# A change to a kernel

A Trainium2 kernel in raw Bass. Each change is traced through the code before it is run; then its result is given, and at the end why.

## The inputs

The reference program's inputs, by name, type and shape:

~~~text
L0_attn_x: float32 [2, 1024, 1024]
L0_attn_wq_a: float32 [256, 1024]
L0_attn_q_a_ln_w: float32 [256]
L0_attn_wq_b: float32 [4096, 256]
L0_attn_wkv_a: float32 [128, 1024]
L0_attn_kv_a_ln_w: float32 [64]
L0_attn_wkv_b: float32 [6144, 64]
L0_attn_wo: float32 [1024, 4096]
L0_ffn_weight: float32 [1024, 1024]
L0_ffn_bias: float32 [1024]
L0_ffn_lora_A: float32 [3, 16, 1024]
L0_ffn_lora_B: float32 [3, 1024, 16]
L0_ffn_lora_start_indices: int32 [4]
~~~

## The kernel

This version passes the check below. Parts that the changes do not touch are left out, as marked.

~~~python
import itertools
from contextlib import ExitStack
import numpy as np
import concourse.bass as bass
from concourse import mybir
ALU = mybir.AluOpType
ACT = mybir.ActivationFunctionType
AX_X = mybir.AxisListType.X
F32 = mybir.dt.float32
F32R = mybir.dt.float32r
BF16 = mybir.dt.bfloat16
I32 = mybir.dt.int32
P = 128
BANK = 512
B, S, D = 2, 1024, 1024
T = B * S
NT = T // P
DT = D // P
H = 32
PAIRS = H // 2
NOPE, ROPE, VD = 64, 64, 128
QHD = NOPE + ROPE
KVR = 64
QR = 256
QRT = QR // P
LAT = QR + KVR + ROPE
RANK = 16
ADAPTERS = 3
STARTS = 4
GATED = 32 * ADAPTERS
QT = S // P
CHUNK = 512
MSCALE = 0.1 * 1.0 * float(np.log(128.0)) + 1.0
SCALE = QHD ** -0.5 * MSCALE * MSCALE
LN_EPS = 1e-5
RMS_EPS = 1e-6
MASKED = -3.0e38
LARGEST = 3.4e38
HI, LO = 0, 1
PASSES = ((HI, HI), (LO, HI), (HI, LO))
class Ctx:
    def __init__(self, nc, stack):
        self.nc, self.stack = nc, stack
    def sb(self, name, shape, dt=F32):
        return self.stack.enter_context(self.nc.sbuf_tensor(name, shape, dt))
    def ps(self, name, shape, dt=F32):
        return self.stack.enter_context(self.nc.psum_tensor(name, shape, dt))
    def sem(self, name):
        return self.stack.enter_context(self.nc.semaphore(name))
def steady(eng, body, steps, lead, lag=0, start=None):
    first = 4
    rounds = (steps - lead) // 2
    for n in range(-lead if start is None else start, first):
        body(n, n % 2, lambda m, n=n: 0 <= n + m < steps)
    with eng.Fori(first // 2, rounds) as r:
        for j in range(2):
            body(r * 2 + j, j, lambda m: True)
    for n in range(2 * rounds, steps + lag):
        body(n, n % 2, lambda m, n=n: 0 <= n + m < steps)
def later(n, least):
    return not isinstance(n, int) or n >= least
# ... lines 62 to 67 left out
        def _(pool):
            nc.gpsimd.memset(k.ident[:], 0.0).then_inc(cleared, 1)
            nc.gpsimd.memset(k.eps_ln[:], LN_EPS)
            nc.gpsimd.memset(k.eps_rms[:], RMS_EPS)
            pool.wait_ge(cleared, 1)
            nc.gpsimd.affine_select(out=k.ident[:], in_=k.ident[:], compare_op=ALU.not_equal, fill=1.0, base=0,
                                    pattern=[[-1, P]], channel_multiplier=1).then_inc(made, 1)
            pool.wait_ge(made, 1)
# ... lines 76 to 130 left out
def loads_of(n, j):
    return (n - j) * 8 + 16
SLOTS = 4
PIECES = B * DT
AHEAD = DT + 2
def ffn_steps(eng, step):
    def has(n):
        return lambda m: n + m < NT
    step(1, 1, 0, range(DT, AHEAD), has(1))
    for n in range(2, NT // 2):
        step(n, n % 2, 0, range(n + DT, n + DT + 1), has(n))
    with eng.Fori(NT // 4, NT // 2 - 2) as r:
        for j in range(2):
            step(r * 2 + j, j, 1, (), lambda m: True)
    for n in range(NT - 4, NT):
        step(n, n % 2, 1, (), has(n))
def ffn_phase(nc, tag, k, src_d, dst_d, bias_d, sum_d, w_d=None, adapters=None):
    with ExitStack() as stack:
# ... lines 149 to 186 left out
        def _(sp):
            def load_x(m, jm):
                sp.dma_start(f.xt[:, jm, :], src_d[bass.ds(m * P, P), :]).then_inc(f.x_in[jm], 16)
            def load_w(i):
                src = sum_d[i * P:(i + 1) * P, :] if w_d is None else w_d[:, (i % DT) * D:(i % DT + 1) * D]
                sp.dma_start(w_in[:, i % SLOTS, :], src).then_inc(w_loaded[i % SLOTS], 16)
            def renew(i):
                if w_d is not None:
                    sp.wait_ge(summed, i + 1)
                    sp.dma_start(sum_d[i * P:(i + 1) * P, :], w_in[:, i % SLOTS, :]).then_inc(w_stored[i % SLOTS], 16)
                i = i - 1
                if 0 <= i < PIECES - SLOTS:
                    sp.wait_ge(w_lo[i % 2], i // 2 + 1)
                    if w_d is not None:
                        sp.wait_ge(w_stored[i % SLOTS], 16 * (i // SLOTS + 1))
                    load_w(i + SLOTS)
            load_x(0, 0)
            if w_d is not None:
                a_d, b_d, starts_d = adapters
                sp.dma_start(starts[:], starts_d.rearrange("(a n) -> a n", a=1).to_broadcast([GATED, STARTS])).then_inc(starts_in, 16)
                sp.dma_start(lora_a[:], a_d[:, :]).then_inc(a_in, 16)
                sp.dma_start(lora_b[:], b_d[:, :]).then_inc(b_in, 16)
            load_w(0)
            load_x(1, 1)
            sp.dma_start(bias_half[:], bias_d.rearrange("(a n) -> a n", a=1).to_broadcast([P, D])).then_inc(bias_in, 16)
            for i in range(1, SLOTS):
                load_w(i)
            for i in range(DT):
                renew(i)
                if i in (1, 2):
                    sp.wait_ge(f.normed, i)
                    sp.wait_ge(with_bias, i)
                    load_x(i + 1, (i + 1) % 2)
            def step(n, j, b, pieces, has):
                if not later(n, 2):
                    sp.wait_ge(result, 2)
                    sp.dma_start(dst_d[0:P, :], xo[:, 0, :]).then_inc(stored[0], 16)
                if has(3):
                    sp.wait_ge(f.normed, n + 2)
                    sp.wait_ge(with_bias, n + 2)
                    load_x(n + 3, (j + 1) % 2)
                for i in pieces:
                    renew(i)
                sp.wait_ge(result, n * 2 + 2)
                sp.dma_start(dst_d[bass.ds(n * P, P), :], xo[:, j, :]).then_inc(stored[j], 16)
            ffn_steps(sp, step)
            for j in range(2):
                sp.wait_ge(stored[j], 16 * NT // 2)
            if w_d is not None:
                for j in range(SLOTS):
                    sp.wait_ge(w_stored[j], 16 * PIECES // SLOTS)
        @block.gpsimd
        def _(pool):
            def add_bias(n, j):
                pool.wait_ge(f.x_in[j], loads_of(n, j))
                if later(n, 2):
                    pool.wait_ge(stored[j], (n - j) * 8)
                nc.gpsimd.tensor_tensor(xo[:, j, :], f.xt[:, j, :], bias_half[:], ALU.add).then_inc(with_bias, 1)
            def pieces_low(pieces):
                for i in pieces:
                    if i % 2 == 0:
                        pool.wait_ge(w_hi, i + 1)
                        low(nc.gpsimd, i)
            if w_d is not None:
                for a in range(ADAPTERS):
                    nc.gpsimd.memset(wanted[32 * a:32 * a + 32, :], float(a + 2)).then_inc(numbered, 1)
            pieces_low([0])
            pool.wait_ge(halved, 1)
            add_bias(0, 0)
            pieces_low([2])
            add_bias(1, 1)
            pieces_low(range(4, DT))
            def step(n, j, b, pieces, has):
                pieces_low(pieces)
                if has(1):
                    add_bias(n + 1, (j + 1) % 2)
            ffn_steps(pool, step)
        @block.scalar
        def _(act):
            def pieces_hi(pieces):
                for i in pieces:
                    piece_ready(act, i)
                    nc.scalar.activation(weff[:, i // DT, HI, i % DT, :], w_in[:, i % SLOTS, :], ACT.Copy).then_inc(w_hi, 1)
            f.root_of(nc, act, k.eps_ln[:], 0, 0)
            pieces_hi([0])
            f.root_of(nc, act, k.eps_ln[:], 1, 1)
            for n in range(2):
                f.split_hi(nc, act, n, n, product, 2)
            for i in range(1, DT):
                pieces_hi([i])
                if i in (4, 5):
                    f.root_of(nc, act, k.eps_ln[:], i - 2, i % 2)
            def step(n, j, b, pieces, has):
                if has(1):
                    f.split_hi(nc, act, n + 1, (j + 1) % 2, product, 2)
                pieces_hi(pieces)
                if has(2) and later(n, 2):
                    f.root_of(nc, act, k.eps_ln[:], n + 2, j)
            ffn_steps(act, step)
        @block.tensor
        def _(pe):
            def outer_products(i):
                if w_d is None:
                    return
                if i >= 1:
                    pe.wait_ge(summed, i)
                else:
                    pe.wait_ge(b_in, 16)
                if i % DT == 0:
                    pe.wait_ge(gate, i // DT + 1)
                for half in range(2):
                    ins = nc.tensor.matmul(ps_w[:, half, :], gated[:, i // DT, (i % DT) * P:(i % DT + 1) * P],
                                           lora_b[:, half * BANK:(half + 1) * BANK], start=True, stop=True)
                ins.then_inc(outer, 1)
            f.turn(nc, pe, k.ident, 0, 0)
            outer_products(0)
            outer_products(1)
            f.turn(nc, pe, k.ident, 1, 1)
            for i in range(DT):
                if i + 2 <= DT:
                    outer_products(i + 2)
                pe.wait_ge(w_hi, i + 1)
                pe.wait_ge(w_lo[i % 2], i // 2 + 1)
                for tile in range(2):
                    pe.wait_ge(f.lo, tile * 2 + 2)
                    for half in range(2):
                        for n, (a, m) in enumerate(PASSES):
                            ins = nc.tensor.matmul(psy[:, tile, half, :], f.xT[:, tile, a, i, :],
                                                   weff[:, 0, m, i, half * BANK:(half + 1) * BANK],
                                                   start=(i == 0 and n == 0), stop=(i == DT - 1 and n == 2))
                        if i == DT - 1:
                            ins.then_inc(product, 1)
            def step(n, j, b, pieces, has):
                if has(1):
                    f.turn(nc, pe, k.ident, n + 1, (j + 1) % 2)
                for i in pieces:
                    if i > DT:
                        outer_products(i)
                if later(n, 2):
                    pe.wait_ge(f.lo, n * 2 + 2)
                    pe.wait_ge(result, n * 2 - 2)
                    if b == 1:
                        pe.wait_ge(w_lo[0], PIECES // 2)
                        pe.wait_ge(w_lo[1], PIECES // 2)
                    for half in range(2):
                        for i, (a, m) in enumerate(PASSES):
                            for dt in range(DT):
                                ins = nc.tensor.matmul(psy[:, j, half, :], f.xT[:, j, a, dt, :],
                                                       weff[:, b, m, dt, half * BANK:(half + 1) * BANK],
                                                       start=(i == 0 and dt == 0), stop=(i == 2 and dt == DT - 1))
                        ins.then_inc(product, 1)
            ffn_steps(pe, step)
        @block.vector
        def _(dve):
            def make_pieces(pieces):
                for i in pieces:
                    if w_d is not None:
                        dve.wait_ge(w_loaded[i % SLOTS], 16 * (i // SLOTS + 1))
                        dve.wait_ge(outer, i + 1)
                        nc.vector.tensor_tensor(w_in[:, i % SLOTS, :], ps_w[:].rearrange("p a n -> p (a n)"),
                                                w_in[:, i % SLOTS, :], ALU.add).then_inc(summed, 1)
                    if i % 2 == 1:
                        dve.wait_ge(w_hi, i + 1)
                        low(nc.vector, i)
            def choose():
                links = itertools.count(1)
                def link(ins):
                    ins.then_inc(chain, 1)
                    dve.wait_ge(chain, next(links))
                dve.wait_ge(starts_in, 16)
                dve.wait_ge(numbered, ADAPTERS)
                link(nc.vector.tensor_copy(startf[:], starts[:]))
                for b in range(B):
                    link(nc.vector.tensor_scalar(hit[:, b, :], startf[:], float(b), None, ALU.is_le))
                    link(nc.vector.reduce_sum(count[:, b:b + 1], hit[:, b, :], AX_X))
                    link(nc.vector.tensor_scalar(chosen[:, b:b + 1], count[:, b:b + 1], wanted[:, 0:1], None, ALU.is_equal))
            def gate_of(b):
                dve.wait_ge(a_in, 16)
                nc.vector.tensor_scalar(gated[:, b, :], lora_a[:], chosen[:, b:b + 1], None, ALU.mult).then_inc(gate, 1)
            def results(n, j):
                dve.wait_ge(with_bias, n + 1)
                for half in range(2):
                    dve.wait_ge(product, n * 2 + half + 1)
                    w = slice(half * BANK, (half + 1) * BANK)
                    nc.vector.scalar_tensor_tensor(out=xo[:, j, w], in0=psy[:, j, half, :], scalar=0.5,
                                                         in1=xo[:, j, w], op0=ALU.mult, op1=ALU.add).then_inc(result, 1)
            if w_d is not None:
                choose()
            f.stats_of(nc, dve, 0, 0, loads_of(0, 0))
            f.normalise(nc, dve, 0, 0)
            if w_d is not None:
                gate_of(0)
            make_pieces([0])
            f.stats_of(nc, dve, 1, 1, loads_of(1, 1))
            f.split_lo(nc, dve, 0, 0)
            f.normalise(nc, dve, 1, 1)
            make_pieces([1])
            f.split_lo(nc, dve, 1, 1)
            if w_d is not None:
                gate_of(1)
            dve.wait_ge(bias_in, 16)
            nc.vector.tensor_scalar(bias_half[:], bias_half[:], 0.5, None, ALU.mult).then_inc(halved, 1)
            for i in range(2, DT):
                make_pieces([i])
                if i in (3, 4):
                    f.stats_of(nc, dve, i - 1, (i - 1) % 2, loads_of(i - 1, (i - 1) % 2))
                if i in (5, 6):
                    dve.wait_ge(f.turned, 2 * (i - 4))
                    f.normalise(nc, dve, i - 3, (i - 3) % 2)
            def step(n, j, b, pieces, has):
                if not later(n, 2):
                    results(0, 0)
                if has(1):
                    f.split_lo(nc, dve, n + 1, (j + 1) % 2)
                make_pieces(pieces)
                if has(2) and later(n, 2):
                    f.stats_of(nc, dve, n + 2, j, loads_of(n + 2, j))
                    dve.wait_ge(f.turned, n * 2 + 2)
                    f.normalise(nc, dve, n + 2, j)
                results(n, j)
            ffn_steps(dve, step)
def latents_phase(nc, k, src_d, args, ahead, v_d):
    wa_d, lnw_d, cos_d, sin_d = args
    wa_v = wa_d.rearrange("p (a n) -> p a n", a=DT)
    tag = "l_"
    with ExitStack() as stack:
        c = Ctx(nc, stack)
        f = Front(c, tag)
        wa_in = c.sb("wa_in", [P, DT, LAT])
        wa = c.sb("wa", [P, 2, DT, LAT], F32R)
        lnw = c.sb("lnw", [P, QR + KVR])
        cos = c.sb("l_cos", [P, NT, ROPE])
        sin = c.sb("l_sin", [P, NT, ROPE])
        squares = c.sb("squares", [P, 2, QR + KVR])
        ss = c.sb("ss", [P, 2, 2])
        rms = c.sb("rms", [P, 2, 2])
        inv = c.sb("l_invs", [P, 2, 2])
        lat = c.sb("lat", [P, 2, LAT])
        rot = c.sb("rot", [P, 2, 2, ROPE])
        shift = c.sb("l_shift", [P, 2, 1])
        shifted = c.sem("l_shifted")
        psl = c.ps("psl", [P, 2, BANK])
        ps2 = c.ps("ps2", [P, 2, BANK])
        w_loaded = [c.sem(f"l_w_loaded{g}") for g in range(4)]
        w_hi, w_lo = c.sem("l_w_hi"), c.sem("l_w_lo")
        small_in, scaled = c.sem("l_small_in"), c.sem("l_scaled")
        mask_cleared, mask_made = c.sem("mask_cleared"), c.sem("mask_made")
        product, rooted, inverted = c.sem("l_product"), c.sem("l_rooted"), c.sem("l_inverted")
        squared = c.sem("l_squared")
        partial, latent = c.sem("l_partial"), c.sem("l_latent")
        turned2, hi2, lo2 = c.sem("l_turned2"), c.sem("l_hi2"), c.sem("l_lo2")
        block = stack.enter_context(nc.Block())
        @block.sync
        def _(sp):
            for m in range(2):
                sp.dma_start(f.xt[:, m, :], src_d[m * P:(m + 1) * P, :]).then_inc(f.x_in[m], 16)
                for g in (2 * m, 2 * m + 1):
                    sp.dma_start(wa_in[:, 2 * g:2 * g + 2, :], wa_v[:, 2 * g:2 * g + 2, :]).then_inc(w_loaded[g], 16)
            sp.dma_start(lnw[:], lnw_d.rearrange("(a n) -> a n", a=1).to_broadcast([P, QR + KVR])).then_inc(small_in, 16)
            sp.dma_start(cos[:], cos_d.rearrange("(t p) n -> p t n", p=P)).then_inc(small_in, 16)
            sp.dma_start(sin[:], sin_d.rearrange("(t p) n -> p t n", p=P)).then_inc(small_in, 16)
            def step(n, j, has):
                if has(2):
                    sp.wait_ge(f.normed, n + 1)
                    sp.dma_start(f.xt[:, j, :], src_d[bass.ds((n + 2) * P, P), :]).then_inc(f.x_in[j], 16)
                if has(-1):
                    sp.wait_ge(latent, n)
                    sp.dma_start(v_d[bass.ds((n - 1) * P, P), :], lat[:, (j + 1) % 2, QR:QR + KVR]).then_inc(k.v_stored[(j + 1) % 2], 16)
            steady(sp, step, NT, 2, 1, start=0)
            wn_d, wpe_d, cosT_d, sinT_d = ahead
            sp.dma_start(k.wn[:].rearrange("p e n -> p (e n)"), wn_d[0]).then_inc(k.wn_in, 16)
            sp.dma_start(k.wpe[:].rearrange("p e r n -> p (e r n)"), wpe_d[0]).then_inc(k.wn_in, 16)
            sp.dma_start(k.cosT[KVR:P, :], cosT_d[KVR:P, :]).then_inc(k.tab_in, 16)
            half = ROPE // 2
            for x in (0, half):
                sp.dma_start(k.sinT[KVR + x:KVR + x + half, :], sinT_d[KVR + half - x:KVR + ROPE - x, :]).then_inc(k.tab_in, 16)
        @block.gpsimd
        def _(pool):
            for g in range(4):
                pool.wait_ge(w_hi, g + 1)
                nc.gpsimd.tensor_tensor(wa[:, LO, 2 * g:2 * g + 2, :], wa_in[:, 2 * g:2 * g + 2, :],
                                        wa[:, HI, 2 * g:2 * g + 2, :].bitcast(F32), ALU.subtract).then_inc(w_lo, 1)
            nc.gpsimd.memset(k.mask[:], 0.0).then_inc(mask_cleared, 1)
            pool.wait_ge(mask_cleared, 1)
            diagonal = k.mask[:, S - P:S]
            nc.gpsimd.affine_select(out=diagonal, in_=diagonal, compare_op=ALU.is_ge, fill=MASKED, base=0,
                                    pattern=[[-1, P]], channel_multiplier=1).then_inc(mask_made, 1)
            pool.wait_ge(mask_made, 1)
        @block.scalar
        def _(act):
            def weights_hi(g):
                act.wait_ge(w_loaded[g], 16)
                nc.scalar.activation(wa[:, HI, 2 * g:2 * g + 2, :], wa_in[:, 2 * g:2 * g + 2, :], ACT.Copy).then_inc(w_hi, 1)
            def step(n, j, has):
                if not later(n, -1):
                    for g in ((0, 1), (2, 3))[n + 3]:
                        weights_hi(g)
                jm = (j + 1) % 2
                if has(0):
                    act.wait_ge(product, n + 1)
                    if later(n, 2):
                        act.wait_ge(inverted, n - 1)
                        act.wait_ge(squared, n - 1)
                    nc.scalar.activation(squares[:, j, 0:QR], psl[:, j, 0:QR], ACT.Square,
                                         accum_out=ss[:, j, 0:1])
                    nc.scalar.activation(squares[:, j, QR:QR + KVR], psl[:, j, QR:QR + KVR], ACT.Square,
                                         accum_out=ss[:, j, 1:2]).then_inc(squared, 1)
                    act.wait_ge(squared, n + 1)
                    nc.scalar.activation(rms[:, j, 0:1], ss[:, j, 0:1], ACT.Sqrt, bias=k.eps_rms[:], scale=1.0 / QR)
                    nc.scalar.activation(rms[:, j, 1:2], ss[:, j, 1:2], ACT.Sqrt, bias=k.eps_rms[:], scale=1.0 / KVR).then_inc(rooted, 1)
                if has(3):
                    f.root_of(nc, act, k.eps_ln[:], n + 3, jm)
                if has(2):
                    f.split_hi(nc, act, n + 2, j, product, 1)
                if has(-1):
                    m = n - 1
                    act.wait_ge(turned2, n)
                    nc.scalar.activation(k.qnT[:, HI, :, bass.ds(m * P, P)], ps2[:, jm, 0:QR].rearrange("p (r n) -> p r n", r=QRT), ACT.Copy)
                    nc.scalar.activation(k.keyT[:, HI, bass.ds(m * P, P)], ps2[:, jm, QR:LAT], ACT.Copy).then_inc(hi2, 1)
                if has(3):
                    if later(n, -1):
                        act.wait_ge(f.turned, n * 2 + 4)
                    act.wait_ge(shifted, n + 4)
                    nc.scalar.activation(f.xn[:, jm, :], f.xt[:, jm, :], ACT.Identity, bias=shift[:, jm, :],
                                         scale=f.rstd[:, jm, :]).then_inc(f.normed, 1)
            steady(act, step, NT, 3, 1)
        @block.tensor
        def _(pe):
            def step(n, j, has):
                if has(1):
                    f.turn(nc, pe, k.ident, n + 1, (j + 1) % 2)
                if has(0):
                    if not later(n, 1):
                        pe.wait_ge(w_hi, 4)
                    pe.wait_ge(f.lo, n * 2 + 2)
                    if later(n, 2):
                        pe.wait_ge(latent, n - 1)
                    for i, (a, m) in enumerate(PASSES):
                        if m == LO and not later(n, 1):
                            pe.wait_ge(w_lo, 4)
                        for dt in range(DT):
                            ins = nc.tensor.matmul(psl[:, j, 0:LAT], f.xT[:, j, a, dt, :], wa[:, m, dt, :],
                                                   start=(i == 0 and dt == 0), stop=(i == 2 and dt == DT - 1))
                    ins.then_inc(product, 1)
                if has(-1):
                    jm = (j + 1) % 2
                    pe.wait_ge(latent, n)
                    if later(n, 3):
                        pe.wait_ge(lo2, n - 2)
                    for r in range(LAT // P):
                        ins = nc.tensor.transpose(ps2[:, jm, r * P:(r + 1) * P], lat[:, jm, r * P:(r + 1) * P], k.ident[:])
                    ins.then_inc(turned2, 1)
            steady(pe, step, NT, 2, 1)
        @block.vector
        def _(dve):
            def step(n, j, has):
                jm = (j + 1) % 2
                if has(3):
                    f.stats_of(nc, dve, n + 3, jm, loads_of(n + 3, jm))
                if not later(n, 1) and n == 0:
                    dve.wait_ge(small_in, 48)
                    nc.vector.tensor_scalar(lnw[:, 0:QR], lnw[:, 0:QR], SCALE, None, ALU.mult).then_inc(scaled, 1)
                    dve.wait_ge(scaled, 1)
                if has(0):
                    dve.wait_ge(rooted, n + 1)
                    nc.vector.reciprocal(inv[:, j, :], rms[:, j, :]).then_inc(inverted, 1)
                    pe_cols = psl[:, j, QR + KVR:LAT]
                    half = ROPE // 2
                    if later(n, 2):
                        dve.wait_ge(turned2, n - 1)
                        dve.wait_ge(k.v_stored[j], loads_of(n - 2, j))
                    nc.vector.tensor_tensor(rot[:, j, 0, :], pe_cols, cos[:, bass.ds(n, 1), :].rearrange("p a n -> p (a n)"), ALU.mult)
                    nc.vector.tensor_tensor(rot[:, j, 1, 0:half], pe_cols[:, half:ROPE],
                                            sin[:, bass.ds(n, 1), 0:half].rearrange("p a n -> p (a n)"), ALU.mult)
                    nc.vector.tensor_tensor(rot[:, j, 1, half:ROPE], pe_cols[:, 0:half],
                                            sin[:, bass.ds(n, 1), half:ROPE].rearrange("p a n -> p (a n)"), ALU.mult).then_inc(partial, 1)
                    dve.wait_ge(inverted, n + 1)
                    nc.vector.scalar_tensor_tensor(out=lat[:, j, 0:QR], in0=psl[:, j, 0:QR], scalar=inv[:, j, 0:1],
                                                   in1=lnw[:, 0:QR], op0=ALU.mult, op1=ALU.mult)
                    nc.vector.scalar_tensor_tensor(out=lat[:, j, QR:QR + KVR], in0=psl[:, j, QR:QR + KVR], scalar=inv[:, j, 1:2],
                                                   in1=lnw[:, QR:QR + KVR], op0=ALU.mult, op1=ALU.mult)
                    dve.wait_ge(partial, n + 1)
                    nc.vector.tensor_tensor(lat[:, j, QR + KVR:LAT], rot[:, j, 0, :], rot[:, j, 1, :], ALU.add).then_inc(latent, 1)
                if has(3):
                    if later(n, -1):
                        dve.wait_ge(f.normed, n + 2)
                    f.invert(nc, dve, n + 3, jm)
                    dve.wait_ge(f.inv, n + 4)
                    nc.vector.tensor_scalar(shift[:, jm, :], f.mv[:, jm, 0:1], f.rstd[:, jm, :], -1.0, ALU.mult, ALU.mult).then_inc(shifted, 1)
                if has(2):
                    f.split_lo(nc, dve, n + 2, j)
                if has(-1):
                    m = n - 1
                    dve.wait_ge(hi2, n)
                    nc.vector.tensor_tensor(k.qnT[:, LO, :, bass.ds(m * P, P)], ps2[:, jm, 0:QR].rearrange("p (r n) -> p r n", r=QRT),
                                            k.qnT[:, HI, :, bass.ds(m * P, P)].bitcast(F32), ALU.subtract)
                    nc.vector.tensor_tensor(k.keyT[:, LO, bass.ds(m * P, P)], ps2[:, jm, QR:LAT],
                                            k.keyT[:, HI, bass.ds(m * P, P)].bitcast(F32), ALU.subtract).then_inc(lo2, 1)
            steady(dve, step, NT, 3, 1)
TILES = 2 * QT
RING = 8
BLOCKS = P // 32
PE_STEP = ("S8-1 F0-1 S9-1 F1-1 Q0+0 S10-1 S11-1 Q1+0 S12-1 S13-1 W0-1 S14-1 S15-1 Q2+0 Q3+0 S0+0 S1+0 S2+0 S3+0 S4+0 "
           "S5+0 S6+0 S7+0 V0-1 V1-1 V2-1 V3-1 V4-1 V5-1 V6-1 V7-1")
ACT_STEP = ("F0-1 F1-1 E8-1 Q0+0 E9-1 E10-1 Q1+0 E11-1 W0-1 H0+0 E12-1 E13-1 H1+0 E14-1 E15-1 Q2+0 Q3+0 E0+0 E1+0 E2+0 "
            "E3+0 E4+0 E5+0 E6+0 H2+0 E7+0 H3+0 O0-1 O1-1 O2-1 O3-1")
DVE_STEP = ("M15-1 T12-1 T13-1 M0+0 T14-1 M1+0 M2+0 M3+0 T15-1 M4+0 M5+0 T0+0 R1-1 T1+0 T2+0 M6+0 T3+0 M7+0 T4+0 T5+0 "
            "T6+0 R0+0 T7+0 O0-1 M8+0 O1-1 F0+0 M9+0 O2-1 T8+0 F1+0 M10+0 M11+0 T9+0 O3-1 M12+0 M13+0 T10+0 T11+0 "
            "M14+0")
POOL_STEP = ("B2+0 B3+0 A0+1 A1+1 B0+1 B1+1 P0-1 P1-1 A2+1 A3+1")
SP_STEP = ("X1-1 Y0-1 Y1-1 K0+0 L0+0 X0+0 Z0+0")
def parse(table):
    return [(job[0], int(job[1:-2]), int(job[-2:])) for job in table.split()]
def bank_of(job, n):
    return {"Q": n, "F": n, "W": 2}[job]
def banks_of(job, n):
    return range(4) if job == "V" else [bank_of(job, n)] if job in "QFW" else []
class Round:
    def __init__(self, it, first=False, last=False):
        self.it, self.first, self.last = it, first, last
    def absent(self, job, s):
        if job == "F" or job == "K":
            return s % 2 == 0 or (self.last and s > 0)
        return job == "L" and (s % 2 == 1 or self.last)
    def jobs(self, table):
        for step in range(-1 if self.first else 0, 4 if self.last else 2):
            for job, n, shift in parse(table):
                s = step + shift
                if not self.absent(job, s) and not (self.first and s < 0) and not (self.last and s > 1) \
                        and (shift > 0 or step >= 0) and (shift < 0 or step < 2):
                    yield job, n, s
    def bank_users(self, table):
        if self.first:
            earlier = [("F", 0, -1), ("F", 1, -1)]
        else:
            earlier = [(job, n, s - 2) for job, n, s in Round(0).jobs(table)]
        latest = {bank: job for job in earlier for bank in banks_of(job[0], job[1])}
        for job, n, s in self.jobs(table):
            opens = job != "V" or n == 0
            yield (job, n, s), [(bank, *latest[bank]) for bank in banks_of(job, n) if opens and bank in latest]
            for bank in banks_of(job, n):
                latest[bank] = job, n, s
def rounds(eng, body):
    body(Round(0, first=True))
    with eng.Fori(1, PAIRS - 1) as it:
        body(Round(it))
    body(Round(PAIRS - 1, last=True))
def attention_phase(nc, k, args, oT_d, rinv_d, wvo_d, v_d):
    wn_d, wpe_d, wv_d, wo_d = args
    with ExitStack() as stack:
        c = Ctx(nc, stack)
        wn, wpe, cosT, sinT, wn_in, tab_in = k.wn, k.wpe, k.cosT, k.sinT, k.wn_in, k.tab_in
        wv = c.sb("wv", [P, 2, KVR])
        wo = c.sb("wo", [P, 2, D])
        wvo = c.sb("wvo", [P, BANK])
        wq = c.sb("wq", [P, 2, 2, QRT, QHD], F32R)
        q = c.sb("q", [P, 2, 2, S], F32R)
        prob = c.sb("prob", [P, RING, S])
        pT = c.sb("pT", [P, 2, QT, S])
        val = c.sb("val", [P, B, BLOCKS, QT, KVR])
        negmax = c.sb("negmax", [P, 8])
        rowsum = c.sb("rowsum", [P, 32])
        rinv = c.sb("rinv", [P, 32])
        rinvT = c.sb("rinvT", [P, 4, 32])
        psS = c.ps("psS", [P, 2, 2 * BANK])
        psV = c.ps("psV", [P, 4, BANK])
        wo_in, v_in = c.sem("wo_in"), [c.sem(f"v_in{b}") for b in range(B)]
        scored, maxed, allowed, exped, turned = c.sem("scored"), c.sem("maxed"), c.sem("allowed"), c.sem("exped"), c.sem("p_turned")
        zeroed, recip, r_turned = c.sem("zeroed"), c.sem("recip"), c.sem("r_turned")
        r_stored, r_loaded = c.sem("r_stored"), [c.sem(f"r_loaded{ch}") for ch in range(2)]
        valued, copied, evicted, scaled = c.sem("valued"), c.sem("copied"), c.sem("evicted"), c.sem("scaled")
        o_stored = [c.sem(f"o_stored{ch}") for ch in range(2)]
        q_done, q_copied, rope_parts, roped = c.sem("q_done"), c.sem("q_copied"), c.sem("rope_parts"), c.sem("roped")
        q_hi, q_lo = c.sem("q_hi"), c.sem("q_lo")
        f_done, f_hi, f_split = c.sem("f_done"), c.sem("f_hi"), c.sem("f_split")
        w_done, w_copied, w_stored = c.sem("w_done"), c.sem("w_copied"), c.sem("w_stored")
        block = stack.enter_context(nc.Block())
        def spare(e, t0, t1):
            return pT[:, e, t0:t1, CHUNK:S]
# ... lines 666 to 677 left out
        def column(n, s):
            return 2 * QT * (s % 2) + n // 8 * QT + n % 2 * 4 + n // 2 % 4
        def folds(it, n, s):
            return 2 * (it + (s + 1) // 2) + n + 1
        def upper(bank):
            return (cosT, sinT)[bank // 2][0:KVR, bank % 2 * BANK:(bank % 2 + 1) * BANK]
# ... lines 684 to 686 left out
        def _(sp):
            def load_fold(pair):
                sp.dma_start(wn[:], wn_d[bass.ds(pair, 1), :, :].rearrange("a p n -> (a p) n").rearrange("p (e n) -> p e n", e=2)).then_inc(wn_in, 16)
                sp.dma_start(wpe[:].rearrange("p e r n -> p (e r n)"), wpe_d[bass.ds(pair, 1), :, :].rearrange("a p n -> (a p) n")).then_inc(wn_in, 16)
            def load_out(pair):
                sp.dma_start(wv[:].rearrange("p e n -> p (e n)"), wv_d[bass.ds(pair, 1), :, :].rearrange("a p n -> (a p) n")).then_inc(wo_in, 16)
                sp.dma_start(wo[:].rearrange("p e n -> p (e n)"), wo_d[bass.ds(pair, 1), :, :].rearrange("a p n -> (a p) n")).then_inc(wo_in, 16)
            load_out(0)
            for j in range(2):
                sp.wait_ge(k.v_stored[j], 8 * NT)
            for b in range(B):
                for i in range(BLOCKS):
                    rows = v_d[b * S:(b + 1) * S, :].rearrange("(m a c) v -> c a m v", a=BLOCKS, c=32)
                    for a in range(BLOCKS):
                        sp.dma_start(val[32 * i:32 * i + 32, b, a, :, :], rows[:, a, :, :]).then_inc(v_in[b], 16)
            def turn_scales(it, ch, s):
                step, x = it * 2 + s, 2 * QT * (s % 2) + QT * ch
                rows = rinv_d[bass.ds(step, 1), ch * S:(ch + 1) * S].rearrange("a (c q) -> (a c) q", q=P)
                sp.wait_ge(r_turned, step * 2 + ch + 1)
                for g in range(BLOCKS):
                    if g == BLOCKS - 1 and later(step, 1):
                        sp.wait_ge(scaled, step * 2 + ch - 1)
                    sp.dma_start(rows[:, 32 * g:32 * g + 32], rinvT[32 * g + x:32 * g + x + QT, x // QT, :]).then_inc(r_stored, 16)
                sp.wait_ge(r_stored, step * 128 + ch * 64 + 64)
                for e in range(2):
                    x = ch * S + e * CHUNK
                    sp.dma_start(o_scale[KVR * e:KVR * e + KVR, ch, :],
                                 rinv_d[bass.ds(step, 1), x:x + CHUNK].to_broadcast([KVR, CHUNK])).then_inc(r_loaded[ch], 16)
            def store_o(it, ch, s):
                b, pair = s % 2, it + s // 2
                sp.wait_ge(scaled, (it * 2 + s) * 2 + ch + 1)
                sp.dma_start(oT_d[bass.ds(pair * P, P), b * S + ch * CHUNK:b * S + (ch + 1) * CHUNK], o_raw[:, ch, :]).then_inc(o_stored[ch], 16)
            def store_w(it, s):
                half, pair = s % 2, it + s // 2
                sp.wait_ge(w_copied, it * 2 + s + 1)
                sp.dma_start(wvo_d[bass.ds(pair * P, P), half * BANK:(half + 1) * BANK],
                             wvo[:]).then_inc(w_stored, 16)
            def body(r):
                for job, n, s in r.jobs(SP_STEP):
                    if job == "X":
                        turn_scales(r.it, n, s)
                    elif job == "Y":
                        store_o(r.it, n, s)
                    elif job == "Z":
                        store_w(r.it, s)
                    elif job == "L":
                        sp.wait_ge(f_split, folds(r.it, 1, s - 1))
                        load_fold(r.it + s // 2 + 1)
                    elif job == "K":
                        sp.wait_ge(w_copied, r.it * 2 + s + 1)
                        load_out(r.it + (s + 1) // 2)
            rounds(sp, body)
            for ch in range(2):
                sp.wait_ge(o_stored[ch], 16 * 2 * PAIRS)
            sp.wait_ge(w_stored, 16 * 2 * PAIRS)
        @block.tensor
        def _(pe):
# ... lines 744 to 753 left out
            def fold_queries(e):
                for t in range(QRT):
                    ins = nc.tensor.matmul(psV[:, e, t * NOPE:(t + 1) * NOPE], wn[:, e, t * P:(t + 1) * P], wn[:, e, QR:QR + KVR],
                                           start=True, stop=True)
                ins.then_inc(f_done, 1)
# ... lines 759 to 825 left out
        def _(act):
            def split_queries_hi(e, count):
                act.wait_ge(f_done, count)
                nc.scalar.activation(wq[:, HI, e, :, 0:NOPE], psV[:, e, 0:QRT * NOPE].rearrange("p (t n) -> p t n", t=QRT), ACT.Copy)
                nc.scalar.activation(wq[:, HI, e, :, NOPE:QHD], wpe[:, e, :, :], ACT.Copy).then_inc(f_hi, 1)
            def copy_queries(it, n, s):
                number = (it * 2 + s) * 4 + n
                act.wait_ge(q_done, number + 1)
                if later(number, 2):
                    act.wait_ge(q_lo, number - 1)
                nc.scalar.activation(qf[:, n % 2, :], psV[:, n, :], ACT.Copy)
                nc.scalar.activation(swapped[64:96, n % 2, :], psV[96:128, n, :], ACT.Copy)
                nc.scalar.activation(swapped[96:128, n % 2, :], psV[64:96, n, :], ACT.Copy).then_inc(q_copied, 1)
            def query_hi(it, n, s):
                step, row = it * 2 + s, (4 * (n // 2) + 3) * 2 + n % 2
                act.wait_ge(roped, step * 4 + n + 1)
                if later(step, 1):
                    act.wait_ge(scored, (step - 1) * TILES + row + 1)
                nc.scalar.activation(q[:, n % 2, HI, n // 2 * CHUNK:(n // 2 + 1) * CHUNK], qf[:, n % 2, :], ACT.Copy).then_inc(q_hi, 1)
            def exponentials(it, n, s):
                step, width = it * 2 + s, (n // 2 + 1) * P
                act.wait_ge(maxed, step * TILES + n + 1)
                if n % 8 == 0 and later(step, 2):
                    act.wait_ge(recip, step * 2 - 3 + n // 8)
                row = prob[:, n % RING, 0:width]
                nc.scalar.activation(row, row, ACT.Exp, bias=negmax[:, n % 8:n % 8 + 1], scale=-1.0,
                                     accum_out=rowsum[:, column(n, s):column(n, s) + 1]).then_inc(exped, 1)
            def copy_output_weights(it, s):
                act.wait_ge(w_done, it * 2 + s + 1)
                if later(it * 2 + s, 1):
                    act.wait_ge(w_stored, it * 32 + s * 16)
                nc.scalar.activation(wvo[:], psV[:, 2, :], ACT.Copy).then_inc(w_copied, 1)
            def evict_values(it, bank, s):
                step = it * 2 + s
                act.wait_ge(valued, step * QT + QT)
                if later(step, 1):
                    act.wait_ge(evicted, step * 4 + bank - 3)
                nc.scalar.activation(upper(bank), psV[KVR:P, bank, :], ACT.Copy).then_inc(copied, 1)
            for e in range(2):
                split_queries_hi(e, e + 1)
            def body(r):
                for job, n, s in r.jobs(ACT_STEP):
                    if job == "E":
                        exponentials(r.it, n, s)
                    elif job == "Q":
                        copy_queries(r.it, n, s)
                    elif job == "H":
                        query_hi(r.it, n, s)
                    elif job == "W":
                        copy_output_weights(r.it, s)
                    elif job == "O":
                        evict_values(r.it, n, s)
                    elif job == "F":
                        split_queries_hi(n, folds(r.it, n, s))
            rounds(act, body)
        @block.vector
        def _(dve):
            def split_queries_lo(e, count):
                dve.wait_ge(f_hi, count)
                nc.vector.tensor_tensor(wq[:, LO, e, :, NOPE:QHD], wpe[:, e, :, :], wq[:, HI, e, :, NOPE:QHD].bitcast(F32), ALU.subtract)
                nc.vector.tensor_tensor(wq[:, LO, e, :, 0:NOPE], psV[:, e, 0:QRT * NOPE].rearrange("p (t n) -> p t n", t=QRT),
                                        wq[:, HI, e, :, 0:NOPE].bitcast(F32), ALU.subtract).then_inc(f_split, 1)
            def maxima(it, n, s):
                li, width = (it * 2 + s) * TILES + n, (n // 2 + 1) * P
                dve.wait_ge(scored, li + 1)
                if later(li, RING):
                    dve.wait_ge(turned, li - RING + 1)
                dve.sem_inc(allowed, 1)
                nc.vector.tensor_tensor_reduce(out=prob[:, n % RING, 0:width], in0=place(n), in1=k.mask[:, S - width:S],
                                               scale=-1.0, scalar=LARGEST, op0=ALU.add, op1=ALU.min,
                                               accum_out=negmax[:, n % 8:n % 8 + 1]).then_inc(maxed, 1)
            def transposes(it, n, s):
                step, t, width = it * 2 + s, n // 2, (n // 2 + 1) * P
                dve.wait_ge(exped, step * TILES + n + 1)
                if later(step, 1):
                    dve.wait_ge(valued, (step - 1) * QT + t + 1)
                nc.vector.transpose(pT[:, n % 2, t, 0:width], prob[:, n % RING, 0:width]).then_inc(turned, 1)
            def row_scales(it, ch, s):
                step, x = it * 2 + s, 2 * QT * (s % 2) + QT * ch
                number = step * 2 + ch
                dve.wait_ge(exped, step * TILES + (ch + 1) * QT)
                if later(number, 1):
                    dve.wait_ge(r_turned, number)
                nc.vector.reciprocal(rinv[:, x:x + QT], rowsum[:, x:x + QT]).then_inc(recip, 1)
                dve.wait_ge(recip, number + 1)
                if later(number, 4):
                    dve.wait_ge(r_stored, number * 64 - 192)
                nc.vector.transpose(rinvT[:, x // QT, :], rinv[:]).then_inc(r_turned, 1)
            def join_values(it, bank, s):
                step = it * 2 + s
                dve.wait_ge(copied, step * 4 + bank + 1)
                if later(step, 1):
                    for ch in range(2):
                        dve.wait_ge(o_stored[ch], step * 16)
                for e in range(2):
                    x = slice(e * 32 * QT, (e + 1) * 32 * QT)
                    halves = [y.rearrange("p (h t r) -> p h t r", h=2, r=32) for y in (psV[0:KVR, bank, x], upper(bank)[:, x])]
                    ins = nc.vector.tensor_tensor(by_block(o_raw, bank)[KVR * e:KVR * e + KVR], halves[0], halves[1], ALU.add)
                ins.then_inc(evicted, 1)
            nc.vector.memset(rinv[:], 1.0).then_inc(zeroed, 1)
            dve.wait_ge(zeroed, 1)
            for e in range(2):
                split_queries_lo(e, e + 1)
            def body(r):
                for job, n, s in r.jobs(DVE_STEP):
                    if job == "M":
                        maxima(r.it, n, s)
                    elif job == "T":
                        transposes(r.it, n, s)
                    elif job == "R":
                        row_scales(r.it, n, s)
                    elif job == "O":
                        join_values(r.it, n, s)
                    elif job == "F":
                        split_queries_lo(n, folds(r.it, n, s))
            rounds(dve, body)
        @block.gpsimd
        def _(pool):
            def rotate(it, n, s):
                ch, number = n // 2, (it * 2 + s) * 4 + n
                x = slice(ch * CHUNK, (ch + 1) * CHUNK)
                plain, crossed = qf[64:128, n % 2, :], swapped[64:128, n % 2, :]
                pool.wait_ge(q_copied, number + 1)
                nc.gpsimd.tensor_tensor(plain, plain, cosT[64:128, x], ALU.mult).then_inc(rope_parts, 1)
                pool.wait_ge(rope_parts, number * 2 + 1)
                nc.gpsimd.tensor_tensor(crossed, crossed, sinT[64:128, x], ALU.mult).then_inc(rope_parts, 1)
                pool.wait_ge(rope_parts, number * 2 + 2)
                nc.gpsimd.tensor_tensor(plain, plain, crossed, ALU.add).then_inc(roped, 1)
            def query_lo(it, n, s):
                x = slice(n // 2 * CHUNK, (n // 2 + 1) * CHUNK)
                pool.wait_ge(q_hi, (it * 2 + s) * 4 + n + 1)
                nc.gpsimd.tensor_tensor(q[:, n % 2, LO, x], qf[:, n % 2, :], q[:, n % 2, HI, x].bitcast(F32), ALU.subtract).then_inc(q_lo, 1)
            def scale_values(it, ch, s):
                step = it * 2 + s
                pool.wait_ge(evicted, step * 4 + 4)
                pool.wait_ge(r_loaded[ch], step * 32 + 32)
                nc.gpsimd.tensor_tensor(o_raw[:, ch, :], o_raw[:, ch, :], o_scale[:, ch, :], ALU.mult).then_inc(scaled, 1)
            pool.wait_ge(tab_in, 48)
            def finished(it, job, n, s):
                if job == "P":
                    pool.wait_ge(scaled, (it * 2 + s) * 2 + n + 1)
                else:
                    pool.wait_ge(roped if job == "A" else q_lo, (it * 2 + s) * 4 + n + 1)
            def body(r):
                job, n, s = list(Round(0).jobs(POOL_STEP))[-1]
                before = None if r.first else (job, n, s - 2)
                for job, n, s in r.jobs(POOL_STEP):
                    if before:
                        finished(r.it, *before)
                    before = job, n, s
                    if job == "A":
                        rotate(r.it, n, s)
                    elif job == "B":
                        query_lo(r.it, n, s)
                    elif job == "P":
                        scale_values(r.it, n, s)
            rounds(pool, body)
def output_phase(nc, src_d, dst_d, oT_d, wvo_d):
    with ExitStack() as stack:
# ... lines 985 to 1004 left out
        def _(sp):
            def load_o(n):
                for h in range(2):
                    sp.dma_start(o_in[:, half_of(h), :], oT_v[:, half_of(h), bass.ds(n * P, P)]).then_inc(o_loaded[h], 16)
            load_o(0)
            for pair in range(PAIRS):
                if pair >= SLOTS:
                    sp.wait_ge(w_lo, pair - SLOTS + 1)
                sp.dma_start(w_in[:, pair % SLOTS, :], wvo_d[pair * P:(pair + 1) * P, :]).then_inc(w_loaded[pair % SLOTS], 16)
                if pair == SLOTS - 1:
                    sp.wait_ge(o_lo, 2)
                    load_o(1)
            def step(n, j, has):
                if has(1) and later(n, 1):
                    sp.wait_ge(o_lo, n * 2 + 2)
                    load_o(n + 1)
                if has(0):
                    if later(n, 2):
                        sp.wait_ge(result, n * 2 - 2)
                    sp.dma_start(x_in[:, j, :], src_d[bass.ds(n * P, P), :]).then_inc(x_loaded[j], 16)
                if has(-1):
                    sp.wait_ge(result, n * 2)
                    jm = (j + 1) % 2
                    sp.dma_start(dst_d[bass.ds((n - 1) * P, P), :], y[:, jm, :]).then_inc(stored[jm], 16)
            output_steps(sp, step)
            for j in range(2):
                sp.wait_ge(stored[j], 16 * NT // 2)
        @block.scalar
        def _(act):
            def split_hi(n, j, h):
                act.wait_ge(o_loaded[h], n * 16 + 16)
                nc.scalar.activation(o[:, j, HI, half_of(h), :], o_in[:, half_of(h), :], ACT.Copy).then_inc(o_hi, 1)
            for pair in range(PAIRS):
                if pair in (0, 1, 4, 5):
                    split_hi(pair // 4, pair // 4, pair % 2)
                act.wait_ge(w_loaded[pair % SLOTS], 16 * (pair // SLOTS + 1))
                nc.scalar.activation(w[:, HI, pair, :], w_in[:, pair % SLOTS, :], ACT.Copy).then_inc(w_hi, 1)
            def step(n, j, has):
                if has(1) and later(n, 1):
                    jm = (j + 1) % 2
                    act.wait_ge(product, n * 2)
                    for h in range(2):
                        split_hi(n + 1, jm, h)
            output_steps(act, step)
        @block.vector
        def _(dve):
            def split_lo(n, j, h):
                dve.wait_ge(o_hi, n * 2 + h + 1)
                nc.vector.tensor_tensor(o[:, j, LO, half_of(h), :], o_in[:, half_of(h), :],
                                        o[:, j, HI, half_of(h), :].bitcast(F32), ALU.subtract).then_inc(o_lo, 1)
            for pair in range(PAIRS):
                if pair in (0, 1, 4, 5):
                    split_lo(pair // 4, pair // 4, pair % 2)
                dve.wait_ge(w_hi, pair + 1)
                nc.vector.tensor_tensor(w[:, LO, pair, :], w_in[:, pair % SLOTS, :], w[:, HI, pair, :].bitcast(F32), ALU.subtract).then_inc(w_lo, 1)
            def step(n, j, has):
                if has(1) and later(n, 1):
                    jm = (j + 1) % 2
                    for h in range(2):
                        split_lo(n + 1, jm, h)
                if has(0):
                    dve.wait_ge(x_loaded[j], loads_of(n, j))
                    if later(n, 2):
                        dve.wait_ge(stored[j], (n - j) * 8)
                    for half in range(2):
                        x = slice(half * BANK, (half + 1) * BANK)
                        dve.wait_ge(product, n * 2 + half + 1)
                        nc.vector.tensor_tensor(y[:, j, x], psy[:, j, half, :], x_in[:, j, x], ALU.add).then_inc(result, 1)
            output_steps(dve, step)
        @block.tensor
        def _(pe):
            behind = 4
            for p in range(PAIRS + behind):
                for tile, pair in ((0, p), (1, p - behind)):
                    if not 0 <= pair < PAIRS:
                        continue
                    pe.wait_ge(o_lo, 2 * tile + 2 * pair // PAIRS + 1)
                    pe.wait_ge(w_lo, pair + 1)
                    for half in range(2):
                        for i, (a, m) in enumerate(PASSES):
                            ins = nc.tensor.matmul(psy[:, tile, half, :], o[:, tile, a, pair, :], w[:, m, pair, half * BANK:(half + 1) * BANK],
                                                   start=(pair == 0 and i == 0), stop=(pair == PAIRS - 1 and i == 2))
                        if pair == PAIRS - 1:
                            ins.then_inc(product, 1)
            def step(n, j, has):
                if has(0) and later(n, 2):
                    pe.wait_ge(o_lo, n * 2 + 2)
                    pe.wait_ge(result, n * 2 - 2)
                    for half in range(2):
                        for pair in range(PAIRS):
                            for i, (a, m) in enumerate(PASSES):
                                ins = nc.tensor.matmul(psy[:, j, half, :], o[:, j, a, pair, :], w[:, m, pair, half * BANK:(half + 1) * BANK],
                                                       start=(pair == 0 and i == 0), stop=(pair == PAIRS - 1 and i == 2))
                        ins.then_inc(product, 1)
            output_steps(pe, step)
def output_steps(eng, step):
    steady(eng, step, NT, 1, 1, start=0)
def macaron_block(nc, x, wa, lnw, wn, wpe, wv, wo, cos, sin, cosT, sinT, w, bias, lora_a, lora_b, starts, out):
    x1_d = nc.dram_tensor("x1", (T, D), F32).ap()
    x2_d = nc.dram_tensor("x2", (T, D), F32).ap()
    oT_d = nc.dram_tensor("oT", (PAIRS * P, T), F32).ap()
    rinv_d = nc.dram_tensor("row_scales", (2 * PAIRS, 2 * S), F32).ap()
    v_d = nc.dram_tensor("values", (T, KVR), F32).ap()
    wvo_d = nc.dram_tensor("wvo_fold", (PAIRS * P, D), F32).ap()
    sum_d = nc.dram_tensor("w_sum", (PIECES * P, D), F32).ap()
    with ExitStack() as stack:
# ... lines 1111 to 1117 left out
        with ExitStack() as inner:
            ci = Ctx(nc, inner)
            k.qnT = ci.sb("qnT", [P, 2, QRT, T], F32R)
            k.keyT = ci.sb("keyT", [P, 2, T], F32R)
            k.wn = ci.sb("wn", [64, 2, QR + KVR])
            k.wpe = ci.sb("wpe", [P, 2, QRT, ROPE])
            k.cosT, k.sinT = ci.sb("cosT", [P, S]), ci.sb("sinT", [P, S])
            k.mask = ci.sb("mask", [P, S])
            k.wn_in, k.tab_in, k.v_stored = ci.sem("wn_in"), ci.sem("tab_in"), [ci.sem(f"v_stored{j}") for j in range(2)]
            latents_phase(nc, k, x1_d, (wa, lnw, cos, sin), (wn, wpe, cosT, sinT), v_d)
            attention_phase(nc, k, (wn, wpe, wv, wo), oT_d, rinv_d, wvo_d, v_d)
        output_phase(nc, x1_d, x2_d, oT_d, wvo_d)
        ffn_phase(nc, "f2_", k, x2_d, out, bias, sum_d)
# ... lines 1131 to 1135 left out
    def corr_dim(r):
        return dim * math.log(orig_max / (r * 2 * math.pi)) / (2 * math.log(base))
# ... lines 1138 to 1149 left out
def kernel(**inputs):
# ... lines 1151 to 1154 left out
    get = lambda name: _np.asarray(inputs[name])
    wq_b = get("L0_attn_wq_b").reshape(PAIRS, 2, QHD, QR)
    wkv_b = get("L0_attn_wkv_b").reshape(PAIRS, 2, NOPE + VD, KVR)
    wkv_a = get("L0_attn_wkv_a")
# ... lines 1159 to 1162 left out
    data = {
        "x": get("L0_attn_x").reshape(T, D),
        "wa": _np.concatenate([get("L0_attn_wq_a"), wkv_a[:KVR], wkv_a[KVR:][halves]], 0).T.reshape(DT, P, LAT).transpose(1, 0, 2).reshape(P, DT * LAT),
        "lnw": _np.concatenate([get("L0_attn_q_a_ln_w"), get("L0_attn_kv_a_ln_w")]),
        "wn": _np.concatenate([wq_b[:, :, :NOPE], wkv_b[:, :, :NOPE]], 3).transpose(0, 2, 1, 3).reshape(PAIRS, NOPE, 2 * (QR + KVR)),
        "wpe": wq_b[:, :, NOPE:][:, :, halves].reshape(PAIRS, 2, ROPE, QRT, P).transpose(0, 4, 1, 3, 2).reshape(PAIRS, P, 2 * QRT * ROPE),
        "wv": wkv_b[:, :, NOPE:].transpose(0, 2, 1, 3).reshape(PAIRS, VD, 2 * KVR),
# ... lines 1170 to 1181 left out
    for name, a in data.items():
        a = _np.ascontiguousarray(a)
        arrays[f"in_{name}"] = a
        args.append(nc.dram_tensor(f"in_{name}", a.shape, _mybir.dt.from_np(a.dtype), kind="ExternalInput").ap())
    args.append(nc.dram_tensor("out_0", (T, D), F32, kind="ExternalOutput").ap())
# ... lines 1187 to 1190 left out
~~~

## The check

Each version is built for the chip and then run in the instruction-level simulator with its race detector on. The run must end, and the outputs must be finite and agree with the reference within bounds. A version can fail by a data race, a semaphore race, a deadlock, NaN or inf, wrong values, a read of memory that it has not written, or a refusal by the build. The simulator fills memory that was never written with NaN and refuses most reads of bytes that still belong to an earlier tile.

## Change 1, to the kernel above

~~~diff
--- before.py
+++ after.py
@@ -449,10 +449,9 @@
                 if has(2):
                     sp.wait_ge(f.normed, n + 1)
                     sp.dma_start(f.xt[:, j, :], src_d[bass.ds((n + 2) * P, P), :]).then_inc(f.x_in[j], 16)
-                if has(-1):
-                    sp.wait_ge(latent, n)
-                    sp.dma_start(v_d[bass.ds((n - 1) * P, P), :], lat[:, (j + 1) % 2, QR:QR + KVR]).then_inc(k.v_stored[(j + 1) % 2], 16)
-            steady(sp, step, NT, 2, 1, start=0)
+                if has(-2):
+                    sp.wait_ge(latent, n - 1)
+                    sp.dma_start(v_d[bass.ds((n - 2) * P, P), :], lat[:, j, QR:QR + KVR]).then_inc(k.v_stored[j], 16)
             wn_d, wpe_d, cosT_d, sinT_d = ahead
             sp.dma_start(k.wn[:].rearrange("p e n -> p (e n)"), wn_d[0]).then_inc(k.wn_in, 16)
             sp.dma_start(k.wpe[:].rearrange("p e r n -> p (e r n)"), wpe_d[0]).then_inc(k.wn_in, 16)
@@ -460,6 +459,9 @@
             half = ROPE // 2
             for x in (0, half):
                 sp.dma_start(k.sinT[KVR + x:KVR + x + half, :], sinT_d[KVR + half - x:KVR + ROPE - x, :]).then_inc(k.tab_in, 16)
+            steady(sp, step, NT, 2, 2, start=0)
+            for j in range(2):
+                sp.wait_ge(k.v_stored[j], 8 * NT)
         @block.gpsimd
         def _(pool):
             for g in range(4):
~~~

### Trace

1. The diff, in order.
 - Hunk 1a: the `v_d` store in the SP `step` of `latents_phase` moves from tile n-1 to tile n-2. The wait becomes `latent` >= n-1, the slot `lat[:, j]`, the semaphore `k.v_stored[j]`.
 - Hunk 1b: the `steady` call leaves its place, so the loads of `k.wn`, `k.wpe`, `k.cosT`, `k.sinT` (on `wn_in`, `tab_in`) are issued before it.
 - Hunk 2: `steady(sp, step, NT, 2, 2, start=0)` follows those loads, then SP waits for `k.v_stored[j]` >= 8*NT.

2. Trips of the loop. NT = 16, lead 2, so `rounds` = 7. Static n = 0..3, `Fori(2, 7)` gives n = 4..13, static n = 14..17.
 - `has(-2)` is false at n = 0 and 1, true at 2 (tile 0) and 3 (tile 1).
 - In the loop the lambda is always True: n = 4..13 loads tiles 6..15 and stores tiles 2..11, all in range.
 - At n = 14..17, `has(2)` is false and tiles 12..15 are stored.
 So each tile is stored exactly once; lag 2 supplies the two extra trips.

3. Slot and count. Tile n-2 has the parity of n, so `lat[:, j]` is its slot. `latent` rises once per tile, so >= n-1 means tiles 0..n-2 are done: n = 2 waits for 1, n = 9 for 8, n = 17 for 16. The increment sits on the last DVE write of the tile, after the write of `lat[:, j, QR:QR + KVR]`. VectorE's queue is strict FIFO, as the Trainium skill's PSUM page states, and the increment is on an engine instruction rather than a nop.

4. Can DVE overwrite `lat[:, j]` while the delayed store reads it? DVE at step n waits `k.v_stored[j]` >= `loads_of(n - 2, j)` = (n-2-j)*8+16. At n = 2 that is 16, the store of tile 0. At n = 9, j = 1: 64, four stores (tiles 1, 3, 5, 7). At n = 15: 112, seven stores through tile 13. The store of tile n-2 is exactly the one counted, so the overwrite is ordered.

5. Does the later store close a cycle? For the store of tile n-2, DVE step n now needs SP step n, where before SP step n-1 sufficed. SP step n first waits `f.normed` >= n+1.
 - DVE at its step n-1 already passed `dve.wait_ge(f.normed, n + 2)`, that is normed >= n+1 there. At n = 2 that is DVE step 1 with 3.
 - SP step n then waits `latent` >= n-1, supplied by DVE step n-2.
 - DVE step n starts with `stats_of` for tile n+3, whose load is in SP step n+1. That load waits `f.normed` >= n+2, produced by ACT step n-2 from DVE step n-2's `shifted`; SP step n precedes it and needs only `f.normed` >= n+1 and latent n-1.
 - SP step n+1's store comes after its load.
 At the tail, DVE step 14 needs tile 12 (SP step 14, latent 13) and DVE step 15 needs tile 13 (SP step 15, latent 14). Every dependency points to an earlier step, so no cycle forms.

6. Do two stores on one `v_stored` semaphore overlap, so that partial counts mix? The DMA page of the Trainium skill warns of this. Store of tile n needs `latent` for tile n, which DVE produces only after the full count for tile n-2. Stores on one semaphore are serial.

7. The `xt` load keeps its wait on `normed`, which follows ACT's read and, through `shifted`, DVE's statistics. The removed wait `latent` >= n guarded only the store's own `lat` slot.

8. The early loads. `k.wn`, `k.wpe`, `k.cosT`, `k.sinT` are allocated in `inner`, outside the latents stack, so no latents buffer shares their bytes. The printed latents code uses its own `cos` and `sin` and never these tables. Could the bytes still serve the earlier ffn? SP there ends on `stored[j]` = 128, behind every `result`, hence behind `product` and its operands, and on `w_stored`. Counts stay 32 on `wn_in` and 48 on `tab_in`. The bodies of `queries` and part of `macaron_block` are left out.

9. The final wait. Each `v_stored[j]` receives 8 stores of 16 = 128 = 8*NT, so it is met. The attention SP waits for the same 128 again before reading `v_d`; nothing clears it in the printed lines.

10. Weighing. No fault remains. The riskiest access is the delayed read of `lat[:, j]` against DVE's tile n write, closed by `dve.wait_ge(k.v_stored[j], loads_of(n - 2, j))`, with the cycle question closed by `dve.wait_ge(f.normed, n + 2)`. The forecast is a pass.

Verdict before the run: it passes the check (chance of passing: 93 in 100).

### Result

The version passed the check. It also gave the right result on a Trainium2 chip.

## Why change 1 passed

A near version failed with a data race:

~~~text
RaceCondition: Single-core race (core 0)
WRITE(pT) without proper synchronization with prior op READ(lat) that updates v_stored1 to 128, but this WRITE only waited on v_stored1 >= 112. The prior op is SDMA packets on HWDGE queue of SP (qSPDynamicHW) engines 0,1,2,3,4,5,6,7,8,9,10,11,12,13,14,15 (#111 on engine 0).
Prior Instruction I-1999 :  SP DMACopy wait:S[l_latent]>=16 out=[dt.float32@values_set+122880:[[64, 128], [1, 64]]] in=[dt.float32@lat_set+640:[[768, 128], [1, 64]]] queue=qSPDynamicHW mode=Copy oob_is_err=True cce_op=AluOpType.bypass single_packet=False ant_dge_precooked=True  update:S[v_stored1]+=16
[cut]
~~~

From that version to this one:

~~~diff
--- before.py
+++ after.py
@@ -461,4 +461,6 @@
                 sp.dma_start(k.sinT[KVR + x:KVR + x + half, :], sinT_d[KVR + half - x:KVR + ROPE - x, :]).then_inc(k.tab_in, 16)
             steady(sp, step, NT, 2, 2, start=0)
+            for j in range(2):
+                sp.wait_ge(k.v_stored[j], 8 * NT)
         @block.gpsimd
         def _(pool):
~~~

The weak place is the phase boundary. `lat` belongs to the stack of `latents_phase`, and the message shows a later WRITE to `pT` racing with the store's read of `lat`. The near version lacked only the last loop on SP, `sp.wait_ge(k.v_stored[j], 8 * NT)`. Its message names the store that waits for `l_latent` >= 16, tile 15, which raises `v_stored1` to 128, while the `pT` writer had waited only for 112. That 112 equals DVE's last wait on slot 1, `loads_of(13, 1)`, which covers the odd tiles 1 to 13. The attention wait for 128 is on SP, ahead of the `val` loads, so it did not order this write. With the loop, SP leaves the latents block only after all 8 stores per slot have landed.

In the kernel before the change, the table loads followed the last store on SP's queue, and Pool starts with `pool.wait_ge(tab_in, 48)`. The Trainium skill's DMA page says that a later descriptor's completion on one engine's queue implies that an earlier one has finished reading; that this protected `lat` there is likely. Change 1 moves those loads ahead of the stores and so removes that likely cover. The message itself names only the store's own count: the write needed 128 and had waited for 112.

The trace in hindsight. The forecast was right. No conclusion of a step is false, but step 5's sentence that every dependency points to an earlier step is false as worded: by its own lines DVE step n needs SP steps n and n+1. No cycle forms because, in those SP steps, the waits ahead of the store and the load that DVE step n needs lead back to DVE step n-2 or earlier. Step 9 counts the deciding wait correctly, 8 stores of 16 giving 128, but treats it only as a wait that is met; it never says which later writer it holds back. Step 8 tests the moved loads for shared bytes but not for the cover they had likely given the last `lat` read. Step 10 therefore names DVE's rewrite of `lat` as the riskiest access, while the near version failed at the `pT` write. Steps 2 to 7 recount correctly, and the pass is consistent with the cycle check in step 5. Step 8 leaves `queries` and part of `macaron_block` unseen, so its byte check there rested on left-out lines.

To carry over. When a change moves DMA stores to the end of a phase behind loads that used to follow them, check that someone waits for the last store's full count before the next phase reuses the source buffer's bytes.
